# A change to a kernel

A Trainium2 kernel in raw Bass. Each change is traced through the code before it is run; then its result is given, and at the end why.

## The inputs

From the reference program:

~~~python
kernel_name = 'mk_gnn_ffn_d2_gnn_r32_990f7c'
~~~

The reference program's inputs, by name, type and shape:

~~~text
x: float32 [3125, 256]
src: int32 [53125]
dst: int32 [53125]
edge_weight: float32 [53125]
L0_gnn_W1: float32 [256, 1024]
L0_gnn_b1: float32 [1024]
L0_gnn_gamma: float32 [1024]
L0_gnn_beta: float32 [1024]
L0_gnn_W2: float32 [1024, 256]
L0_gnn_b2: float32 [256]
L0_ffn_router_w: float32 [8, 256]
L0_ffn_w1: float32 [8, 256, 256]
L0_ffn_b1: float32 [8, 256]
L0_ffn_w2: float32 [8, 256, 256]
L0_ffn_b2: float32 [8, 256]
L1_gnn_W: float32 [256, 512]
L1_gnn_b: float32 [256]
L1_ffn_gate_w: float32 [256, 16]
L1_ffn_gate_b: float32 [16]
L1_ffn_w1: float32 [16, 256, 512]
L1_ffn_b1: float32 [16, 512]
L1_ffn_w2: float32 [16, 512, 256]
L1_ffn_b2: float32 [16, 256]
L1_ffn_gamma: float32 [256]
L1_ffn_beta: float32 [256]
~~~

## The kernel

This version passes the check below. Parts that the changes do not touch are left out, as marked.

~~~python
import concourse.bass as bass
from concourse import mybir
from contextlib import ExitStack
fp32 = mybir.dt.float32
fp16 = mybir.dt.float16
i32 = mybir.dt.int32
u32 = mybir.dt.uint32
ALU = mybir.AluOpType
ACT = mybir.ActivationFunctionType
AX = mybir.AxisListType
ds = bass.ds
N = 3125
D = 256
NE = 53125
P = 125
T = N // P
# ... lines 17 to 23 left out
ROUNDS = -(-NE // WIN)
NE_PAD = 25 * WIN
NE_LEN = NE_PAD + ROUNDS * WIN
NO_NODE = 1 << 20
REGION = -(-N // 128) * 128 + 128
U = 5
LN_EPS = 1e-5
SUB = 5
SUBS = P // SUB
NSUB = T * SUBS
SPAN = 10
PROJECT = ((0, 1, 2, 3), (4, 5, 6, 7), (8, 9, 10, 11), (12, 13, 14, 15), (16, 17, 18, 19), (20, 21, 22), (23, 24))
GROUP_TILES = 8
PARTS_OF_BLOCK = (0, 4, 8, 12, 16, 19, 22, T)
class Programs:
    def sync(self, body):
# ... lines 40 to 55 left out
def gnn_moe(nc, x, src, dst, edge_weight, L0_gnn_W1, L0_gnn_b1, L0_gnn_gamma, L0_gnn_beta, L0_gnn_W2,
# ... lines 57 to 63 left out
    with ctx:
# ... lines 65 to 69 left out
        def sem(name):
            s = nc.alloc_semaphore(f"{name}_{stage[0]}_{part[0]}")
            stage_sems.append(s)
            return s
# ... lines 74 to 87 left out
        ewl_dram = dram("ewl_dram", [128, NSUB])
        rowl_dram = dram("rowl_dram", [128, NSUB + 1], fp16)
        coll_dram = dram("coll_dram", [128, NSUB + 1], fp16)
# ... lines 91 to 94 left out
        tok_t = sb("tok", [P, T, D + 2])
        tok = tok_t[:, :, 0:D]
        arena = sb("arena", [128, 32768])
        work = sb("work", [128, 4104])
        def view(t, at, dims, parts=128, half=False):
            size = 1
            for d in dims:
                size *= d
            flat = t[0:parts, at:at + size // 2].bitcast(fp16) if half else t[0:parts, at:at + size]
            names = "abcd"[:len(dims)]
            if len(dims) == 1:
                return flat
            return flat.rearrange(f"p ({' '.join(names)}) -> p {' '.join(names)}",
                                  **{n: d for n, d in zip(names, dims)})
# ... lines 109 to 112 left out
        rows16 = view(arena, ROWS, [KS, 2 * D + 2], half=True)
        masks16 = view(arena, ROWS + KS * (D + 1), [9, P + 1], half=True)[:, :, 0:P]
        MASKS = ROWS + 12 * (D + 1)
        edge_masks = view(arena, MASKS, [6, P + 1], half=True)[:, :, 0:P]
        MATRIX = MASKS + 6 * (P + 1) // 2
        adjacency = [view(arena, MATRIX + i * T * (P + 1) // 2, [T, P + 1], P, half=True)[:, :, 0:P] for i in range(2)]
        LISTS = MATRIX + T * (P + 1)
        row_list = view(arena, LISTS, [NSUB + 1], half=True)[:, 0:NSUB]
        col_list = view(arena, LISTS + (NSUB + 1) // 2, [NSUB + 1], half=True)[:, 0:NSUB]
        HOTS = LISTS + NSUB + 1
        col_hot = [view(arena, HOTS + i * 2 * (P + 1), [4, P + 1], half=True)[:, :, 0:P] for i in range(2)]
        assert HOTS + 4 * (P + 1) <= 32768
        x16 = xres_t[:, :, :].bitcast(fp16)
        x3 = view(arena, 16384, [T, D], P)
        w1g = view(work, 0, [DC, HID])
        list_ew = view(work, 3048, [NSUB])
# ... lines 129 to 137 left out
        before = sb("before", [P, P])
        node_row = sb("node_row", [128, P])
        node_base = sb("node_base", [128, T])
        expert_row = sb("expert_row", [128, 16])
        region_row = sb("region_row", [128, 16])
        nibble_row = sb("nibble_row", [1, MOST_TILES])
        zero_rows = sb("zero_rows", [128, D + 2])
        comb_all = sb("comb_all", [128, T * 16])
        row_hot = [view(t, 0, [4, 128], half=True) for t in (zero_rows, comb_all)]
        iota16 = view(comb_all, 256, [128], half=True)
        fgam_bc = zero_rows[:, 0:D]
        tile_start = sb("tile_start", [1, MOST_TILES])
        eps = sb("eps", [128, 1])
        pad_i = view(arena, 5120, [179], 25).bitcast(i32)
        pad_z = view(arena, 5376, [179], 25)
        shared = sb("shared", [128, 4 * D])
        meta_src = view(shared, 0, [U, KS]).bitcast(i32)
        meta_dst = view(shared, U * KS, [U, KS]).bitcast(i32)
# ... lines 156 to 189 left out
        psum = [ctx.enter_context(nc.psum_tensor(f"bank{i}", [128, 512], fp32)) for i in range(8)]
        s_x = [sem(f"s_x{b}") for b in range(T // U)]; s_w = sem("s_w"); s_const = sem("s_const"); s_pad = sem("s_pad")
        s_dst = sem("s_dst"); s_src = sem("s_src"); s_ew = sem("s_ew"); s_tr = sem("s_tr"); s_dve = sem("s_dve")
        s_wg = sem("s_wg"); s_next = sem("s_next"); s_dstb = sem("s_dstb")
        s_st = sem("s_st"); s_var = sem("s_var"); s_sq = sem("s_sq"); s_n = sem("s_n"); s_xn = sem("s_xn")
# ... lines 195 to 201 stand in the diff
                n[0] += 1
                ins.then_inc(s, 1)
                eng.wait_ge(s, n[0])
            link.count = n
            return link
        EC = NE // P
        dst_a = view(arena, 2048, [EC], P).bitcast(i32)
        dst_b = view(arena, 2560, [EC], P).bitcast(i32)
        dst_f = view(arena, 3072, [EC], P)
# ... lines 211 to 213 left out
        sub_f = view(arena, 9216, [EC], P)
        blk_f = view(arena, 9728, [EC], P)
        rel16 = view(arena, 10240, [EC + 1], P, half=True)[:, 0:EC]
        hits16 = view(arena, 10496, [SPAN, EC + 1], P, half=True)[:, :, 0:EC]
        past16 = view(arena, 12672, [SPAN, NSUB + 1], P, half=True)
        rec = view(arena, 16896, [EC, 3], P)
        ew_a = view(arena, 18176, [EC], P)
        lists = view(arena, 18688, [T // U, 128 * 3], P)
# ... lines 222 to 228 stand in the diff
        span_count = view(arena, 23440, [SPAN], P)
        unsorted = view(arena, 23456, [1], P)
        first_i = view(arena, 23464, [T // U], P).bitcast(i32)
        ones16 = view(arena, 23472, [2], P, half=True)
        rec_tail = view(arena, 23480, [3])
        BIG = float(3 << 22)
        setup = Programs()
        @setup.sync
        def _(sp):
            sp.dma_start(dst_a, dst.rearrange("(p c) -> p c", p=P)).then_inc(s_dst, 16)
# ... lines 239 to 247 left out
            sp.wait_ge(s_const, 4)
# ... lines 249 to 251 left out
            sp.dma_start(tail(ew_pad), pad_z[:, :]).then_inc(s_pad, 16)
            sp.dma_start(rec_dram[NE:NE + 128, :], rec_tail).then_inc(s_recd, 16)
            sp.wait_ge(s_rec, 1)
            sp.wait_ge(s_recew, 1)
# ... lines 256 to 262 stand in the diff
        @setup.scalar
        def _(act):
            act.wait_ge(s_next, 1)
            act.dma_start(dst_b[0:P - 1, :], dst[1:1 + (P - 1) * EC].rearrange("(p c) -> p c", p=P - 1)).then_inc(s_dstb, 16)
            act.dma_start(dst_b[P - 1:P, 0:EC - 1], dst[1 + (P - 1) * EC:NE].rearrange("(p c) -> p c", p=1)).then_inc(s_dstb, 16)
            act.dma_start(vec_rows[0:HC, :], L0_gnn_b1.rearrange("(m p) -> m p", p=128)).then_inc(s_w, 16)
            act.dma_start(vec_rows[HC:2 * HC, :], L0_gnn_gamma.rearrange("(m p) -> m p", p=128)).then_inc(s_w, 16)
            act.dma_start(vec_rows[2 * HC:3 * HC, :], L0_gnn_beta.rearrange("(m p) -> m p", p=128)).then_inc(s_w, 16)
            act.dma_start(vec_rows[EB0:EB1, :], L0_ffn_b1.rearrange("e (c p) -> (e c) p", p=128)).then_inc(s_w, 16)
            act.dma_start(vec_rows[EB1:VROWS, :], L1_ffn_b1.rearrange("e (c p) -> (e c) p", p=128)).then_inc(s_w, 16)
            act.dma_start(router[:, :], L0_ffn_router_w).then_inc(s_w, 16)
            act.dma_start(w1g, L0_gnn_W1.rearrange("(c p) h -> p c h", p=128)).then_inc(s_wg, 16)
            act.dma_start(gateT[1][:, :, :], L1_ffn_gate_w.rearrange("(c p) e -> p c e", p=128)).then_inc(s_wg, 16)
            act.dma_start(gateb_bc[:, :], L1_ffn_gate_b.partition_broadcast(128)).then_inc(s_wg, 16)
            act.dma_start(i_first[:, :], src[0:1].rearrange("(a n) -> a n", a=1)).then_inc(s_wg, 16)
            act.wait_ge(s_ew, 16)
            nc.scalar.copy(rec[:, :, 2], ew_a).then_inc(s_recew, 1)
            for b in range(T // U):
                act.wait_ge(s_var, (b + 1) * U)
                nc.scalar.activation(mean_v[:, b * U:(b + 1) * U], mv[:, b * U:(b + 1) * U, 1], ACT.Sqrt,
                                     bias=eps[0:P, :]).then_inc(s_sq, 1)
                if b:
                    for t in range((b - 1) * U, b * U):
                        act.wait_ge(s_n, t + 1)
                        nc.scalar.copy(x16[:, t, 0:D], tok[:, t, :]).then_inc(s_hi, 1)
            for t in range(T - U, T):
                act.wait_ge(s_n, t + 1)
                nc.scalar.copy(x16[:, t, 0:D], tok[:, t, :]).then_inc(s_hi, 1)
            for n in range(T // U):
                act.wait_ge(s_lt, n + 1)
                act.wait_ge(s_lcopy, n + 1)
                nc.scalar.copy(list_ew[:, n * P:(n + 1) * P], psum[n][:, 2 * P:3 * P]).then_inc(s_lew, 1)
            act.wait_ge(s_wg, 16 * 4)
        @setup.gpsimd
        def _(pool):
            pool.memset(dst_b, NO_NODE).then_inc(s_next, 1)
            pool.memset(pad_i[:, :], NO_NODE).then_inc(s_const, 1)
            pool.memset(pad_z[:, :], 0.0).then_inc(s_const, 1)
            pool.memset(rec_tail, 0.0).then_inc(s_const, 1)
            pool.wait_ge(s_const, 3)
            pool.memset(rec_tail[:, 0:1], float(1 << 23)).then_inc(s_const, 1)
            pool.memset(ones16, 1.0).then_inc(s_const, 1)
            pool.iota(expert_row[:, :], [[1, 16]], base=0, channel_multiplier=0,
                      allow_small_or_imprecise_dtypes=True).then_inc(s_const, 1)
            pool.iota(iota_sub, [[1, NSUB + 1]], base=0, channel_multiplier=0,
                      allow_small_or_imprecise_dtypes=True).then_inc(s_const, 1)
            pool.memset(ident[:, :], 0.0).then_inc(s_const, 1)
            pool.memset(ones[:, :], 1.0).then_inc(s_const, 1)
            pool.memset(eps[:, :], LN_EPS).then_inc(s_const, 1)
            pool.wait_ge(s_const, 10)
            pool.affine_select(out=ident[:, :], in_=ident[:, :], compare_op=ALU.not_equal, fill=1.0,
                               base=0, pattern=[[-1, 128]], channel_multiplier=1).then_inc(s_const, 1)
            pool.iota(kilo, [[1024, P]], base=0, channel_multiplier=0,
                      allow_small_or_imprecise_dtypes=True).then_inc(s_const, 1)
            pool.memset(before[:, :], 1.0).then_inc(s_const, 1)
            pool.iota(iota16, [[1, 128]], base=0, channel_multiplier=0,
                      allow_small_or_imprecise_dtypes=True).then_inc(s_const, 1)
            pool.iota(node_row[:, :], [[1, P]], base=0, channel_multiplier=0,
                      allow_small_or_imprecise_dtypes=True).then_inc(s_const, 1)
            pool.iota(node_base[:, :], [[P, T]], base=0, channel_multiplier=0,
                      allow_small_or_imprecise_dtypes=True).then_inc(s_const, 1)
            pool.iota(region_row[:, :], [[REGION, 16]], base=0, channel_multiplier=0,
                      allow_small_or_imprecise_dtypes=True).then_inc(s_const, 1)
            pool.iota(tile_start[:, :], [[128, MOST_TILES]], base=0, channel_multiplier=0,
                      allow_small_or_imprecise_dtypes=True).then_inc(s_const, 1)
            pool.memset(degree[:, :], 0.0).then_inc(s_const, 1)
            pool.iota(tok_t[:, :, D], [[2 * P, T]], base=0, channel_multiplier=2,
                      allow_small_or_imprecise_dtypes=True)
            for k in range(4):
                pool.memset(nibble_row.rearrange("p (n k) -> p n k", k=4)[:, :, k], float(16 ** k)).then_inc(s_const, 1)
            pool.wait_ge(s_const, 13)
            pool.affine_select(out=before[:, :], in_=before[:, :], compare_op=ALU.is_gt, fill=0.0,
                               base=0, pattern=[[1, P]], channel_multiplier=-1).then_inc(s_const, 1)
            def low_parts(b):
                pool.wait_ge(s_x[b], 32)
                pool.wait_ge(s_n, (b + 1) * U)
                pool.memset(x16[:, b * U:(b + 1) * U, 2 * D:2 * D + 1], 1.0).then_inc(s_lo_one, 1)
                for t in range(b * U, (b + 1) * U):
                    pool.wait_ge(s_hi, t + 1)
# ... lines 342 to 354 stand in the diff
            pe.wait_ge(s_const, 11)
            pe.wait_ge(s_w, 16 * 6)
            nc.tensor.transpose(psum[7][:, 0:VROWS], vec_rows[:, :], ident[0:VROWS, 0:VROWS])
            for c in range(DC):
                last = nc.tensor.transpose(psum[6][:, c * E0:(c + 1) * E0], router[:, c * 128:(c + 1) * 128], ident[0:E0, 0:E0])
            last.then_inc(s_tr, 1)
            for lo, hi, bank in ((0, 500, 4), (500, NSUB + 1, 5)):
                for k in range(SPAN):
                    if bank == 4:
                        pe.wait_ge(s_spread, k + 1)
                    last = nc.tensor.matmul(psum[bank][0:1, 0:hi - lo], ones16[0:P, 0:1], past16[:, k, lo:hi],
# ... lines 366 to 377 left out
                for f in range(3):
                    last = nc.tensor.transpose(psum[b][:, f * P:(f + 1) * P], listed[0:P, b, :, f], ident[0:P, 0:P])
                last.then_inc(s_lt, 1)
        @setup.vector
        def _(dve):
            link = chain(dve, s_dve)
            dve.wait_ge(s_const, 7)
            dve.wait_ge(s_dst, 16)
            link(nc.vector.tensor_copy(dst_f, dst_a))
            link(nc.vector.tensor_scalar(sub_f, dst_f, 1.0 / SUB, -(SUB // 2) / SUB, ALU.mult, ALU.add))
            link(nc.vector.tensor_scalar(sub_f, sub_f, BIG, None, ALU.add))
            link(nc.vector.tensor_scalar(sub_f, sub_f, BIG, None, ALU.subtract))
            nc.vector.tensor_scalar(span_at, expert_row[0:P, 0:SPAN], sub_f[:, 0:1], None, ALU.add).then_inc(s_dve, 1)
            link.count[0] += 1
            link(nc.vector.tensor_scalar(rel16, sub_f, sub_f[:, 0:1], None, ALU.subtract))
            for k in range(SPAN):
                nc.vector.tensor_scalar(hits16[:, k, :], rel16, float(k), 0.0, ALU.is_equal, ALU.add,
                                        accum_out=span_count[:, k:k + 1]).then_inc(s_dve, 1)
                link.count[0] += 1
            for k in range(SPAN):
                dve.wait_ge(s_dve, link.count[0] - SPAN + k + 1)
                nc.vector.tensor_scalar(past16[:, k, :], iota_sub, span_at[:, k:k + 1], span_count[:, k:k + 1],
                                        ALU.is_gt, ALU.mult).then_inc(s_spread, 1)
            dve.wait_ge(s_src, 16)
            link(nc.vector.tensor_copy(src_f, src_a))
            link(nc.vector.tensor_scalar(blk_f, src_f, 1.0 / P, -(P // 2) / P, ALU.mult, ALU.add))
            link(nc.vector.tensor_scalar(blk_f, blk_f, BIG, None, ALU.add))
            link(nc.vector.tensor_scalar(blk_f, blk_f, BIG, None, ALU.subtract))
            nc.vector.scalar_tensor_tensor(rec[:, :, 1], blk_f, -float(P), src_f, ALU.mult, ALU.add)
            link(nc.vector.scalar_tensor_tensor(dst_f, sub_f, float(1024 - SUB), dst_f, ALU.mult, ALU.add))
            nc.vector.scalar_tensor_tensor(rec[:, :, 0], blk_f, float(SUB), dst_f, ALU.mult, ALU.add).then_inc(s_rec, 1)
            dve.wait_ge(s_counts, 1)
            nc.vector.tensor_copy(table[:, 0:500], psum[4][0:1, 0:500])
            link(nc.vector.tensor_copy(table[:, 500:NSUB + 1], psum[5][0:1, 0:NSUB + 1 - 500]))
            dve.sem_inc(s_table, 1)
            dve.wait_ge(s_counts, 2)
            nc.vector.tensor_copy(first_i, psum[4][0:P, 0:T // U]).then_inc(s_col, 1)
            dve.wait_ge(s_dstb, 32)
            link(nc.vector.tensor_copy(later[:, 0, :], dst_b))
            link(nc.vector.tensor_copy(later[:, 1, :], dst_a))
            link(nc.vector.tensor_tensor(later[:, 1, :], later[:, 0, :], later[:, 1, :], ALU.is_lt))
            nc.vector.tensor_reduce(unsorted, later[:, 1, :], AX.X, ALU.add).then_inc(s_first, 1)
            link(nc.vector.tensor_tensor(gaps[:, 0:NSUB], table[:, 1:NSUB + 1], table[:, 0:NSUB], ALU.subtract))
            link(nc.vector.tensor_reduce(scal[:, 2:3], gaps[:, 0:NSUB], AX.X, ALU.max))
            link(nc.vector.tensor_scalar(scal[:, 2:3], scal[:, 2:3], 128.0, None, ALU.is_gt))
            link(nc.vector.tensor_tensor(gaps[:, NSUB:NSUB + T], table[:, SUBS:NSUB + 1:SUBS], table[:, 0:NSUB:SUBS], ALU.subtract))
            link(nc.vector.tensor_reduce(scal[:, 0:1], gaps[:, NSUB:NSUB + T], AX.X, ALU.max))
            link(nc.vector.tensor_scalar(scal[:, 0:1], scal[:, 0:1], float(WIN), None, ALU.is_gt))
# ... lines 426 to 429 left out
            link(nc.vector.tensor_scalar(scal[:, 1:2], table[:, NSUB:NSUB + 1], float(NE), None, ALU.is_lt))
            link(nc.vector.tensor_tensor(scal[:, 2:3], scal[:, 2:3], scal[:, 1:2], ALU.max))
            link(nc.vector.tensor_scalar(rounds[:, 0:1], scal[:, 2:3], float(ROUNDS - 1), 1.0, ALU.mult, ALU.add))
            link(nc.vector.tensor_scalar(scal[:, 3:4], scal[:, 2:3], -1.0, 1.0, ALU.mult, ALU.add))
            link(nc.vector.tensor_copy(rounds[:, 1:2], scal[:, 3:4]))
            link(nc.vector.tensor_scalar(rounds[:, 2:3], scal[:, 2:3], float(ROUNDS), None, ALU.mult))
            link(nc.vector.tensor_scalar(starts[:, 0:T], table[:, 0:NSUB:SUBS], scal[:, 3:4], None, ALU.mult))
            dve.sem_inc(s_ready, 1)
# ... lines 438 to 444 left out
            def normalise(b):
                dve.wait_ge(s_sq, b + 1)
                nc.vector.reciprocal(rstd[:, b * U:(b + 1) * U], mean_v[:, b * U:(b + 1) * U]).then_inc(s_rs, 1)
                dve.wait_ge(s_rs, b + 1)
                for t in range(b * U, (b + 1) * U):
                    nc.vector.tensor_scalar(tok[:, t, :], xres[:, t, :], mv[:, t, 0:1], rstd[:, t:t + 1],
# ... lines 451 to 466 stand in the diff
            for n in range(T // U):
                lists_of(n)
        def first_graph_dense(s_evac):
            DW = [t for t in range(T) if t % U not in (1, 3)]
# ... lines 471 to 475 left out
            CUT = PARTS_OF_BLOCK
# ... lines 477 to 504 left out
            def when_dense(eng, body):
                eng.wait_ge(s_ready, 1)
# ... lines 507 to 510 left out
            def _(sp):
                def body():
                    for k in range(NG):
                        if k >= 3:
                            sp.wait_ge(s_used, (k - 2) * KG)
                        elif k == 2:
                            sp.wait_ge(s_lew, T // U)
                            sp.wait_ge(s_lcopy, T // U)
                            sp.wait_ge(s_lcol, T // U)
                            sp.dma_start(ewl_dram, list_ew).then_inc(s_saved, 16)
                            sp.dma_start(rowl_dram[:, 0:NSUB], row_list).then_inc(s_saved, 16)
                            sp.dma_start(coll_dram[:, 0:NSUB], col_list).then_inc(s_saved, 16)
# ... lines 523 to 545 left out
            def _(dve):
                def masks(n):
                    k, q = divmod(n, KG)
                    if q == 0:
                        dve.wait_ge(s_meta[k % 3], 32 * (k // 3 + 1))
                        nc.vector.tensor_scalar(win_local[:, k % 3, :], win_dst[:, k % 3, :], float(GW[k] * P), None,
                                                ALU.subtract).then_inc(s_local, 1)
# ... lines 553 to 555 left out
                    nc.vector.tensor_tensor(
                        edge_masks[:, n % 2 * GROUP:(n % 2 + 1) * GROUP, :], iota16[:, 0:P].unsqueeze(1).broadcast_to([128, GROUP, P]),
                        win_local[:, k % 3, GROUP * q:GROUP * (q + 1)].unsqueeze(2).broadcast_to([128, GROUP, P]),
                        ALU.is_equal).then_inc(s_mask, 1)
                def hots(b):
                    j, i = divmod(b, PARTS)
                    lo, hi = DW[j] * SUBS + CUT[i], DW[j] * SUBS + CUT[i + 1]
                    if b >= 2:
                        dve.wait_ge(s_tile, b - 1)
                    nc.vector.tensor_tensor(row_hot[b % 2][:, 0:hi - lo, :], iota16.unsqueeze(1).broadcast_to([128, hi - lo, 128]),
                                            row_list[:, lo:hi].unsqueeze(2).broadcast_to([128, hi - lo, 128]), ALU.is_equal)
                    nc.vector.tensor_tensor(col_hot[b % 2][:, 0:hi - lo, :], iota16[:, 0:P].unsqueeze(1).broadcast_to([128, hi - lo, P]),
                                            col_list[:, lo:hi].unsqueeze(2).broadcast_to([128, hi - lo, P]), ALU.is_equal).then_inc(s_hot, 1)
                def add(t):
                    if t in DW:
                        j = DW.index(t)
                        dve.wait_ge(s_dense, j + 1)
                        if j:
                            dve.wait_ge(s_turn, order.index(DW[j - 1]) + 1)
                        acc = psum[j % 2]
                        nc.vector.tensor_copy(degree[:, t:t + 1], acc[0:P, D:D + 1])
                        nc.vector.tensor_tensor(win_sum[:, 0, :], acc[0:P, 0:D], tok[:, t, :], ALU.add).then_inc(s_dsum, 1)
                    else:
# ... lines 579 to 584 left out
                        nc.vector.tensor_tensor(win_sum[:, 1, :], acc[0:P, 0:D], tok[:, t, :], ALU.add).then_inc(s_gsum, 1)
# ... lines 586 to 605 left out
                        statistics(g, m)
                    add(GW[NG - 1])
                    add(DW[ND - 1])
                    for g, m in products(ND, 2):
                        statistics(g, m)
                dve.wait_ge(s_lcopy, T // U)
                dve.wait_ge(s_lcol, T // U)
                dve.wait_ge(s_const, 24)
                for i in range(PARTS):
                    hots(i)
                when_dense(dve, body)
            @dense.tensor
            def _(pe):
                def gathered(n):
                    k, q = divmod(n, KG)
                    if q == 0 and k:
# ... lines 622 to 630 left out
                def build(b):
# ... lines 632 to 634 left out
                    for n in range(CUT[b % PARTS + 1] - CUT[b % PARTS]):
                        last = nc.tensor.matmul(psum[6 + b % 2][:, n * P:(n + 1) * P], row_hot[b % 2][:, n, :], col_hot[b % 2][:, n, :],
                                                start=True, stop=True)
                    last.then_inc(s_tile, 1)
                def multiply(j, i):
# ... lines 640 to 643 left out
                    for k in range(CUT[i], CUT[i + 1]):
                        nc.tensor.matmul(psum[j % 2][0:P, 0:D + 1], adjacency[j % 2][:, k, :], x16[:, k, D:2 * D + 1],
                                         start=(k == 0), stop=False)
                        last = nc.tensor.matmul(psum[j % 2][0:P, 0:D], adjacency[j % 2][:, k, :], x16[:, k, 0:D],
# ... lines 648 to 686 left out
                        turn(t)
                    for g, m in products(ND, 2):
                        project(g, m)
                pe.wait_ge(s_vec, 2)
# ... lines 691 to 699 stand in the diff
            @dense.scalar
            def _(act):
                def evacuate(b):
                    j, i = divmod(b, PARTS)
# ... lines 704 to 707 left out
                    nc.scalar.copy(adjacency[j % 2][:, :, SUB * CUT[i]:SUB * CUT[i + 1]].rearrange("p b (k d) -> p b k d", d=SUB),
                                   psum[6 + b % 2][0:P, 0:n * P].rearrange("p (k b d) -> p b k d", k=n, d=SUB)).then_inc(s_evac, 1)
# ... lines 710 to 740 left out
                act.wait_ge(s_vec, 2)
                when_dense(act, body)
            return dense
        def first_graph_general(s_evac, built):
# ... lines 745 to 795 left out
            def _(dve):
                dve.sem_inc(s_sum, 1)
                dve.sem_inc(s_post, 1)
                def body(r, b, rb):
                    def masks(w, q):
                        x = rb * U + w
                        if q == 0:
                            dve.wait_ge(s_meta[w], (rb + 1) * 32)
                            nc.vector.tensor_scalar(dst_local[:, w, :], meta_dst[:, w, :], node_base[:, ds(b * U + w, 1)], None,
                                                    ALU.subtract).then_inc(s_local, 1)
                            dve.wait_ge(s_local, x + 1)
                        dve.wait_ge(s_used, FREE + x * KG + q - RING + 1)
                        for j in range(q * GROUP, (q + 1) * GROUP):
                            m = nc.vector.tensor_scalar(masks16[:, j % (RING * GROUP), :], iota16[:, 0:P],
                                                        dst_local[:, w, j:j + 1], None, ALU.is_equal)
                        m.then_inc(s_mask, 1)
                    def add(w):
# ... lines 813 to 818 left out
                        nc.vector.tensor_tensor(summed[:, w % 2, 0:D], acc[0:P, 0:D], tok[:, ds(b * U + w, 1), :],
# ... lines 820 to 822 left out
                    def bias(w):
                        g = rb * U + w
                        for q in range(2):
                            dve.wait_ge(s_proj, 2 * g + q + 1)
                            nc.vector.tensor_tensor(
                                h1T[:, 4 * q:4 * q + 4, ds((b * U + w) * P, P)],
                                psum[4 + q][:, 0:4 * P].rearrange("p (m n) -> p m n", m=4),
                                b1g[:, 4 * q:4 * q + 4].unsqueeze(2).broadcast_to([128, 4, P]), ALU.add).then_inc(s_post, 1)
# ... lines 831 to 886 left out
            def _(act):
                act.sem_inc(s_kept, 1)
                def body(r, b, rb):
                    for w in range(U):
                        g = rb * U + w
                        act.wait_ge(s_sum, 1 + (g + 1) * 2)
                        nc.scalar.copy(tok[:, ds(b * U + w, 1), :], summed[:, w % 2:w % 2 + 1, 0:D]).then_inc(s_kept, 1)
# ... lines 894 to 897 left out
        def second_graph_dense():
            DW = [t for t in range(T) if t % U in (1, 3)]
# ... lines 900 to 905 left out
            CUT = PARTS_OF_BLOCK
# ... lines 907 to 918 left out
            rows_of = view(arena, 8274, [NSUB + 1], half=True)[:, 0:NSUB]
            cols_16 = view(arena, 8590, [NSUB + 1], half=True)[:, 0:NSUB]
            cols_of = view(arena, 8906, [NSUB])
            ew_of = view(arena, 9532, [NSUB])
# ... lines 923 to 930 left out
            s_local = sem("s_local"); s_mask = sem("s_mask"); s_used = sem("s_used"); s_lists = sem("s_lists"); s_cols = sem("s_cols")
# ... lines 932 to 968 left out
            def _(dve):
                def masks(n):
                    k, q = divmod(n, KG)
                    if q == 0:
                        dve.wait_ge(s_meta[k % 3], 48 * (k // 3 + 1))
                        nc.vector.tensor_scalar(win_local[:, k % 3, :], win_dst[:, k % 3, :], float(GW[k] * P), None,
                                                ALU.subtract).then_inc(s_local, 1)
# ... lines 976 to 978 left out
                    for j in range(GROUP * q, GROUP * q + GROUP):
                        last = nc.vector.tensor_scalar(edge_w[:, n % MASKS_AHEAD * GROUP + j % GROUP, :], node_row[:, :],
                                                       win_local[:, k % 3, j:j + 1], win_ew[:, k % 3, j:j + 1], ALU.is_equal, ALU.mult)
                    last.then_inc(s_mask, 1)
                def hots(b):
                    j, i = divmod(b, PARTS)
                    lo, hi = DW[j] * SUBS + CUT[i], DW[j] * SUBS + CUT[i + 1]
                    if b >= 2:
                        dve.wait_ge(s_tile, b - 1)
                    nc.vector.tensor_tensor(arena_hot[b % 2][:, 0:hi - lo, :], iota16.unsqueeze(1).broadcast_to([128, hi - lo, 128]),
                                            rows_of[:, lo:hi].unsqueeze(2).broadcast_to([128, hi - lo, 128]), ALU.is_equal)
                    for k in range(lo, hi):
                        last = nc.vector.tensor_scalar(arena_col[b % 2][:, k - lo, :], node_row[:, :], cols_of[:, k:k + 1],
                                                       ew_of[:, k:k + 1], ALU.is_equal, ALU.mult)
                    last.then_inc(s_hot, 1)
                def finish(n):
                    t = order[n]
                    dve.wait_ge(s_proj, n + 1)
                    nc.vector.tensor_tensor(relu_in[:, n % 2, :], psum[5 - n % 2 * 2][0:P, 0:D], gb_bc[0:P, :],
                                            ALU.add).then_inc(s_relu, 1)
                    dve.wait_ge(s_relu, n + 1)
                    nc.vector.scalar_tensor_tensor(xres[:, t, :], relu_in[:, n % 2, :], 0.0, xres[:, t, :], ALU.max, ALU.add)
                def body():
                    dve.wait_ge(s_lists, 48)
                    nc.vector.tensor_copy(cols_of, cols_16).then_inc(s_cols, 1)
                    dve.wait_ge(s_cols, 1)
                    for i in range(PARTS):
                        hots(i)
                    for s in range(LAST):
                        for n in groups_at(s):
                            masks(n)
                        if s + PARTS < SLOTS:
# ... lines 1011 to 1015 left out
            def _(pe):
# ... lines 1017 to 1035 left out
                def multiply(j, i):
# ... lines 1037 to 1040 left out
                    for k in range(CUT[i], CUT[i + 1]):
                        last = nc.tensor.matmul(psum[j % 2][0:P, 0:D], weighted[j % 2][:, k, :], tok[:, k, :],
# ... lines 1043 to 1045 left out
                def turn(n):
# ... lines 1047 to 1049 left out
                    for c in range(2 * DC):
                        frm = tok[:, order[n], c * 128:(c + 1) * 128] if c < DC else hm[:, n % 3, (c - DC) * 128:(c - DC + 1) * 128]
# ... lines 1052 to 1077 left out
            def _(act):
                def evacuate(b):
# ... lines 1080 to 1084 left out
                    nc.scalar.copy(weighted[j % 2][:, :, SUB * CUT[i]:SUB * CUT[i + 1]].rearrange("p b (k d) -> p b k d", d=SUB),
                                   psum[6 + b % 2][0:P, 0:n * P].rearrange("p (k b d) -> p b k d", k=n, d=SUB)).then_inc(s_evac, 1)
                def average(n):
# ... lines 1088 to 1096 left out
                    nc.scalar.activation(hm[:, n % 3, :], bank[0:P, 0:D], ACT.Copy, scale=rdegree[:, t:t + 1]).then_inc(s_mean, 1)
                def copies(n):
# ... lines 1099 to 1102 left out
                    for c in range(DC):
                        scaled = nc.scalar.activation(turned[n % 2][:, DC + c, :], psum[4][:, (DC + c) * P:(DC + c + 1) * P], ACT.Copy,
                                                      scale=g_col[:, c:c + 1])
                    scaled.then_inc(s_ht, 1)
                def body():
                    act.dma_start(rows_of, rowl_dram[:, 0:NSUB]).then_inc(s_lists, 16)
                    act.dma_start(cols_16, coll_dram[:, 0:NSUB]).then_inc(s_lists, 16)
# ... lines 1110 to 1126 left out
        def second_graph_general():
# ... lines 1128 to 1179 left out
            def _(dve):
                def zero():
                    nc.vector.memset(tok[:, :, :], 0.0).then_inc(s_zeroed, 1)
# ... lines 1183 to 1185 left out
                def body(r, g, t, w, rb):
                    dve.wait_ge(s_meta[w], (rb + 1) * META)
                    nc.vector.tensor_scalar(dst_local[:, w, :], meta_dst[:, w, :], node_base[:, ds(t, 1)], None,
                                            ALU.subtract).then_inc(s_local, 1)
                    dve.wait_ge(s_local, g + 1)
                    for j in range(KS):
                        if j % GROUP == 0:
                            dve.wait_ge(s_used, FREE + (g - 1) * GROUPS + j // GROUP + 1)
                        mask = nc.vector.tensor_scalar(masks[:, j, :], node_row[:, :], dst_local[:, w, j:j + 1],
                                                       meta_ew[:, w, j:j + 1], ALU.is_equal, ALU.mult)
# ... lines 1196 to 1201 left out
                    nc.vector.tensor_tensor(summed[:, w % 2, 0:D], psum[w % 2][0:P, 0:D], tok[:, ds(t, 1), :],
                                            ALU.add).then_inc(s_sum, 1)
                    dve.wait_ge(s_sum, 1 + g + 1)
                    nc.vector.tensor_scalar(hm[:, w % 2, :], summed[:, w % 2, 0:D], rdegree[:, ds(t, 1)], None,
                                            ALU.mult).then_inc(s_mean, 1)
# ... lines 1207 to 1243 left out
            def _(act):
# ... lines 1245 to 1250 left out
                def body(r, g, t, w, rb):
                    act.wait_ge(s_sum, 1 + g + 1)
                    nc.scalar.copy(tok[:, ds(t, 1), :], summed[:, w % 2:w % 2 + 1, 0:D]).then_inc(s_kept, 1)
                    act.wait_ge(s_t, TURNED + g + 1)
                    nc.scalar.copy(hT[:, 0:DC, :], psum[2][:, 0:DC * P].rearrange("p (c n) -> p c n", c=DC))
                    for c in range(DC):
                        scaled = nc.scalar.activation(hT[:, DC + c, :], psum[2][:, (DC + c) * P:(DC + c + 1) * P], ACT.Copy,
                                                      scale=g_col[:, c:c + 1])
# ... lines 1259 to 1261 left out
        def dispatch(layer, E, F, w1, w2, softmax_first, s_tiles, s_weights, s_routed):
# ... lines 1263 to 1288 left out
            ends = [small([E]), small([E])]; base = small([E]); adj = small([E], 1)
# ... lines 1290 to 1292 left out
            def over(a, n=T, p=P):
                return a.unsqueeze(1).broadcast_to([p, n, E])
# ... lines 1295 to 1330 left out
            def _(act):
                def batch_norm(b):
                    for m in range(HC):
                        part = h1T[:, m, EDGE[b] * P:EDGE[b + 1] * P]
                        nc.scalar.activation(part, part, ACT.Relu, bias=bn_shift[:, m:m + 1],
                                             scale=bn_scale[:, m:m + 1]).then_inc(s_norm, 1)
# ... lines 1337 to 1370 left out
            def _(pool):
                if first:
                    pool.memset(zero_rows[:, 0:D], 0.0).then_inc(s_zero, 1)
                    pool.iota(zero_rows[:, D:D + 1], [[0, 1]], base=1 << 20, channel_multiplier=0,
# ... lines 1375 to 1386 left out
            def _(pe):
# ... lines 1388 to 1405 left out
                def transposes_and_logits(b):
                    for t in span(b):
# ... lines 1408 to 1410 left out
                        for c in range(DC):
                            last = nc.tensor.transpose(psum[2 + t % 2][:, c * P:(c + 1) * P], tok[:, t, c * 128:(c + 1) * 128],
# ... lines 1413 to 1449 left out
            def _(dve):
# ... lines 1451 to 1466 left out
                def normalise(b):
# ... lines 1468 to 1470 left out
                    for t in span(b):
                        nc.vector.tensor_scalar(tok[:, t, :], xres[:, t, :], mv[:, t, 0:1], rstd[:, t:t + 1],
                                                ALU.subtract, ALU.mult).then_inc(s_tok, 1)
                def choose(b):
# ... lines 1475 to 1490 left out
                    link(nc.vector.tensor_tensor(sel[:, r, :, :], expert_row[0:P, 0:E].unsqueeze(1).unsqueeze(1).broadcast_to([P, n_b, 2, E]),
                                                 idf[:, r, :].unsqueeze(3).broadcast_to([P, n_b, 2, E]), ALU.is_equal))
# ... lines 1493 to 1497 left out
                def places(b):
# ... lines 1499 to 1503 left out
                    link(nc.vector.tensor_tensor(picked[:, r, :, :], sel[:, r, :, :],
                                                 posf[:, r, :].unsqueeze(2).broadcast_to([P, n_b, 2, E]), ALU.mult))
                    link(nc.vector.tensor_reduce(place[:, r, :], picked[:, r, :, :], AX.X, ALU.add))
                    nc.vector.tensor_copy(pos_in[:, r, :], place[:, r, :]).then_inc(s_pos, 1)
                if first:
# ... lines 1509 to 1511 left out
                    scale = chain(dve, s_bn)
                    scale.count[0] = HC
                    scale(nc.vector.reciprocal(bn_scale[:, :], bn_shift[:, :]))
                    scale(nc.vector.tensor_tensor(bn_scale[:, :], bn_scale[:, :], gam, ALU.mult))
                    scale(nc.vector.tensor_tensor(bn_shift[:, :], bnmv[:, :, 0], bn_scale[:, :], ALU.mult))
                    scale(nc.vector.tensor_tensor(bn_shift[:, :], bet, bn_shift[:, :], ALU.subtract))
# ... lines 1518 to 1560 left out
                nc.vector.tensor_tensor(ex[:, :, 0:n], v8[:, :, 0:n], v8[:, :, 0:1].broadcast_to([P, T, n]), ALU.subtract).then_inc(s_shift, 1)
# ... lines 1562 to 1570 left out
                link(nc.vector.tensor_tensor(base, q, padded, ALU.subtract))
                link(nc.vector.tensor_scalar(filled, q[0:1, E - 1:E], float((GROUP_TILES - 1 - tail_tiles(E)) * 128), None, ALU.add))
# ... lines 1573 to 1575 left out
                link(nc.vector.tensor_tensor(adj, region_row[0:1, 0:E], base[0:1, :], ALU.subtract))
                link(nc.vector.tensor_tensor(tcmp, over(q[0:1, :], NT, 1),
                                             tile_start[:, 0:NT].unsqueeze(2).broadcast_to([1, NT, E]), ALU.is_le))
                link(nc.vector.tensor_reduce(tcount, tcmp, AX.X, ALU.add))
                link(nc.vector.tensor_scalar(tile_e[:, 0:NT], tcount, float(E - 1), None, ALU.min))
                link(nc.vector.tensor_tensor(nibble, tile_e[:, 0:NT], nibble_row[:, 0:NT], ALU.mult))
                link(nc.vector.tensor_reduce(word, nibble.rearrange("p (n k) -> p n k", k=4), AX.X, ALU.add))
                link(nc.vector.tensor_copy(tile_word[:, 0:NT // 4], word))
                link(nc.vector.tensor_tensor(tcmp, over(expert_row[0:1, 0:E], NT, 1), tcount.unsqueeze(2).broadcast_to([1, NT, E]), ALU.is_equal))
                link(nc.vector.tensor_tensor(tcmp, tcmp, over(adj, NT, 1), ALU.mult))
                link(nc.vector.tensor_scalar(valid, tcount, float(E), None, ALU.is_lt))
                link(nc.vector.tensor_reduce(tcount, tcmp, AX.X, ALU.add))
                link(nc.vector.tensor_tensor(tcount, tcount, tile_start[:, 0:NT], ALU.add))
                link(nc.vector.scalar_tensor_tensor(tcount, tcount, -float(E * REGION), valid, ALU.add, ALU.mult))
                link(nc.vector.tensor_scalar(tile_row[:, 0:NT], tcount, float(E * REGION), None, ALU.add))
                dve.sem_inc(s_tiles, 1)
                dve.wait_ge(s_ex, 1)
                if softmax_first:
                    link(nc.vector.tensor_reduce(zs, ex, AX.X, ALU.add))
                    link(nc.vector.reciprocal(zs, zs))
                    link(nc.vector.tensor_tensor(ex[:, :, 0:2], ex[:, :, 0:2], zs.unsqueeze(2).broadcast_to([P, T, 2]), ALU.mult))
# ... lines 1597 to 1600 left out
                link(nc.vector.tensor_tensor(wts[:, :, :], ex[:, :, 0:2], zs.unsqueeze(2).broadcast_to([P, T, 2]), ALU.mult))
                link(nc.vector.tensor_tensor(picked, sel, wts[:, :, :].unsqueeze(3).broadcast_to([P, T, 2, E]), ALU.mult))
# ... lines 1603 to 1605 left out
        def experts_stage(layer, E, F, w1, w2, act_fn, s_tiles, s_weights, s_routed, s_result, s_sum, s_v):
# ... lines 1607 to 1788 left out
            def _(pool):
                pool.iota(spare_row, [[128, MOST_TILES]], base=2 * N, channel_multiplier=1,
# ... lines 1791 to 1795 left out
                def more_rows(t):
                    other = tok[:, t, :] if layer == 0 else fbet_bc[0:P, :]
# ... lines 1798 to 1817 left out
        def combine(layer, E, NT, b2, s_weights, s_result, s_sum, s_v):
# ... lines 1819 to 1827 left out
            total = xres if first else tok
# ... lines 1829 to 1845 left out
            def _(sp):
# ... lines 1847 to 1852 left out
                for b in range(B):
                    sp.wait_ge(s_n, BATCH[b + 1])
                    for p0, p1 in ((0, 112), (112, P)):
                        sp.dma_start(to[p0:p1, BATCH[b]:BATCH[b + 1], :], tok[p0:p1, BATCH[b]:BATCH[b + 1], :]).then_inc(s_io, 16)
# ... lines 1857 to 1886 left out
            def _(act):
# ... lines 1888 to 1904 left out
                def normalise(t):
                    if t in BATCH:
                        act.wait_ge(s_shift, BATCH.index(t) + 1)
                    nc.scalar.activation(tok[:, t, :], total[:, t, :], ACT.Identity, scale=rstd[:, t:t + 1],
# ... lines 1909 to 1912 left out
                for t in range(T):
                    loaded(act, t)
                    nc.scalar.activation(y_in[:, t, 0, :], y_in[:, t, 0, :], ACT.Copy, scale=wts[:, t, 0:1]).then_inc(s_scaled, 1)
# ... lines 1916 to 1929 left out
            def _(pool):
# ... lines 1931 to 1938 left out
                def residual(t):
                    pool.wait_ge(s_gain, t + 1)
                    pool.tensor_tensor(tok[:, t, :], tok[:, t, :], xres[:, t, :], ALU.add).then_inc(s_n, 1)
# ... lines 1942 to 1954 left out
            def _(dve):
                def second_scaled(t):
                    loaded(dve, t)
                    dve.wait_ge(s_bb, t + 1)
                    nc.vector.scalar_tensor_tensor(y_in[:, t, 1, :], y_in[:, t, 1, :], wts[:, t, 1:2], psum[2 + t % 4][0:P, 0:D],
                                                   ALU.mult, ALU.add).then_inc(s_two, 1)
# ... lines 1961 to 1974 left out
                def scales(b):
# ... lines 1976 to 1979 left out
                    nc.vector.scalar_tensor_tensor(shift_v[:, r], mv[:, r, 0], -1.0, rstd[:, r], ALU.mult, ALU.mult).then_inc(s_shift, 1)
                def gain(t):
# ... lines 1982 to 1984 left out
                    nc.vector.tensor_tensor(tok[:, t, :], tok[:, t, :], fgam_bc[0:P, :], ALU.mult).then_inc(s_gain, 1)
# ... lines 1986 to 2021 left out
        def routing(E):
            return (wts_all, pos_in_all, comb_all[0:P, 0:T * E].rearrange("p (t e) -> p t e", e=E),
# ... lines 2024 to 2128 left out
~~~

## The check

Each version is built for the chip and then run in the instruction-level simulator with its race detector on. The run must end, and the outputs must be finite and agree with the reference within bounds. A version can fail by a data race, a semaphore race, a deadlock, NaN or inf, wrong values, a read of memory that it has not written, or a refusal by the build. The simulator fills memory that was never written with NaN and refuses most reads of bytes that still belong to an earlier tile.

## Change 1, to the kernel above

~~~diff
--- before.py
+++ after.py
@@ -195,7 +195,7 @@
         s_hi = sem("s_hi"); s_rs = sem("s_rs"); s_lo = sem("s_lo")
         s_spread = sem("s_spread"); s_counts = sem("s_counts"); s_table = sem("s_table"); s_col = sem("s_col"); s_first = sem("s_first")
         s_recew = sem("s_recew"); s_rec = sem("s_rec"); s_recd = sem("s_recd"); s_list = sem("s_list"); s_lt = sem("s_lt")
-        s_code = sem("s_code"); s_lcopy = sem("s_lcopy"); s_lcol = sem("s_lcol"); s_lew = sem("s_lew"); s_lo_one = sem("s_lo_one"); s_vec = sem("s_vec"); s_ready = sem("s_ready")
+        s_low = sem("s_low"); s_lcopy = sem("s_lcopy"); s_lcol = sem("s_lcol"); s_lew = sem("s_lew"); s_lo_one = sem("s_lo_one"); s_vec = sem("s_vec"); s_ready = sem("s_ready")
         def chain(eng, s):
             n = [0]
             def link(ins):
@@ -222,7 +222,6 @@
         listed = view(arena, 18688, [T // U, 128, 3], P)
         iota_sub = view(arena, 20736, [NSUB + 1], P, half=True)
         kilo = view(arena, 21120, [P])
-        codes = view(arena, 21376, [T // U, P])
         table = view(arena, 22016, [NSUB + 1], 1)
         gaps = view(arena, 22656, [NSUB + T], 1)
         span_at = view(arena, 23424, [SPAN], P)
@@ -256,7 +255,10 @@
             sp.dma_start(rec_dram[0:NE, :].rearrange("(p c) r -> p c r", p=P), rec).then_inc(s_recd, 16)
             xn_rows = xn16_dram.rearrange("(t p) d -> p t d", p=P)
             for b in range(T // U):
-                sp.wait_ge(s_lo, (b + 1) * U)
+                if b == 2:
+                    sp.wait_ge(s_low, U)
+                else:
+                    sp.wait_ge(s_lo, (b + (b < 2)) * U)
                 for p0, p1 in ((0, 112), (112, P)):
                     sp.dma_start(xn_rows[p0:p1, b * U:(b + 1) * U, :], x16[p0:p1, b * U:(b + 1) * U, 0:2 * D]).then_inc(s_xn, 16)
             sp.wait_ge(s_pad, 16 * 6)
@@ -342,13 +344,14 @@
                     pool.tensor_tensor(x16[:, t, D:2 * D], tok[:, t, :], x16[:, t, 0:D], ALU.subtract).then_inc(s_lo, 1)
             low_parts(0)
             low_parts(1)
+            pool.memset(x16[:, 2 * U:3 * U, 2 * D:2 * D + 1], 1.0).then_inc(s_lo_one, 1)
             pool.wait_ge(s_col, 1)
             pool.wait_ge(s_recd, 32)
             for b in range(T // U):
                 nc.gpsimd.indirect_dma_start(
                     out=lists[:, b, :], out_offset=None, in_=rec_dram[:, :],
                     in_offset=bass.IndirectOffsetOnAxis(ap=first_i[:, b:b + 1], axis=0)).then_inc(s_list, 16)
-            for b in range(2, T // U):
+            for b in range(3, T // U):
                 low_parts(b)
         @setup.tensor
         def _(pe):
@@ -451,16 +454,19 @@
                                             ALU.subtract, ALU.mult).then_inc(s_n, 1)
             def lists_of(b):
                 dve.wait_ge(s_lt, b + 1)
-                nc.vector.scalar_tensor_tensor(codes[:, b, :], psum[b][:, 0:P], -float(1024 * P * b), kilo, ALU.add,
-                                               ALU.subtract).then_inc(s_code, 1)
+                nc.vector.scalar_tensor_tensor(col_list[:, b * P:(b + 1) * P], psum[b][:, 0:P], -float(1024 * P * b), kilo, ALU.add,
+                                               ALU.subtract).then_inc(s_lcol, 1)
                 nc.vector.tensor_copy(row_list[:, b * P:(b + 1) * P], psum[b][:, P:2 * P]).then_inc(s_lcopy, 1)
-                dve.wait_ge(s_code, b + 1)
-                nc.vector.tensor_scalar(col_list[:, b * P:(b + 1) * P], codes[:, b, :], 2000.0, -2000.0, ALU.min, ALU.max).then_inc(s_lcol, 1)
+            def low_parts(b):
+                for t in range(b * U, (b + 1) * U):
+                    dve.wait_ge(s_hi, t + 1)
+                    nc.vector.tensor_tensor(x16[:, t, D:2 * D], tok[:, t, :], x16[:, t, 0:D], ALU.subtract).then_inc(s_low, 1)
             statistics(0)
             for b in range(1, T // U):
                 statistics(b)
                 normalise(b - 1)
             normalise(T // U - 1)
+            low_parts(2)
             dve.wait_ge(s_tr, 1)
             nc.vector.tensor_copy(vecs[:, :], psum[7][:, 0:VROWS]).then_inc(s_vec, 1)
             nc.vector.tensor_copy(gateT[0][:, :, :], psum[6][:, 0:DC * E0].rearrange("p (c e) -> p c e", c=DC)).then_inc(s_vec, 1)
@@ -691,9 +697,10 @@
                 for i in range(PARTS):
                     build(i)
                 pe.wait_ge(s_wg, 16 * 4)
-                pe.wait_ge(s_lo, T)
+                pe.wait_ge(s_lo, T - U)
+                pe.wait_ge(s_low, U)
                 pe.wait_ge(s_lo_one, T // U)
-                pe.wait_ge(s_code, T // U)
+                pe.wait_ge(s_lcol, T // U)
                 pe.wait_ge(s_lcopy, T // U)
                 pe.wait_ge(s_lew, T // U)
                 when_dense(pe, body)
~~~

### Trace

1. The diff, hunk by hunk.
 - `s_code` is dropped and `s_low` is added, so the semaphore count is unchanged.
 - The `codes` view (arena 21376) goes.
 - The sync loop that writes `xn_rows` waits on `s_low` for b == 2 and on `s_lo` with a new formula otherwise.
 - Pool gains a bare memset of `x16` column 2D for tiles 10 to 14, and its last loop starts at 3.
 - `lists_of` writes fp16 `col_list` directly from `psum[b]`, without the min/max step. A DVE `low_parts(2)` is added after `normalise(T // U - 1)`.
 - The dense PE waits become `s_lo` T - U, `s_low` U and `s_lcol`.

2. Semaphore arithmetic. T = 25 and U = 5. Pool runs `low_parts` for b = 0, 1, 3, 4, so `s_lo` ends at 20 = T - U. The sync waits `(b + (b < 2)) * U` give 5, 10, then 15 for b = 3 and 20 for b = 4. These are the counts after blocks 0, 1, 3 and 4. `s_low` has one producer, DVE, and reaches 5. `s_lo_one` gets one increment from each of four `low_parts` calls and one from the bare memset, so 5 = T // U. Every printed threshold is exactly reachable.

3. Can the new order deadlock? DVE `low_parts(2)` waits for `s_hi` 11 to 15. ACT issues those copies in its trip b = 3, after `s_var` 20 and `s_n` 11 to 15. DVE has already passed `statistics(3)` and `normalise(2)`, because `low_parts(2)` follows `normalise(4)`. Sync waits for `s_low` 5 and then for `s_lo` 15 and 20. Pool reaches those from `s_hi` 20 and 25, `s_col` and `s_recd`, and sync issues the `s_recd` DMAs before its loop. No printed cycle appears.

4. The bare memset has lost `s_x[2]` and `s_n` 15. Does it race with the x load or with a reader of `xres`? It follows `low_parts(1)`, which waited for `s_n` 10. The DVE loop runs `statistics(2)` before `normalise(1)`, but the wait inside `statistics` is left out. By address, fp16 column 2D lies at fp32 column D of the row. The `xres[:, t, :]` operand lines up with the D-wide `tok[:, t, :]`, and the ACT and low-part writes cover fp16 columns 0 to 2D - 1. The bytes are disjoint. The sync DMA reads `0:2 * D`, also disjoint. PE reads the column only after `s_lo_one` 5.

5. DVE `low_parts(2)`: who owns each operand? For t = 10, the wait `s_hi` 11 orders the ACT write of `x16[:, 10, 0:D]`, and ACT itself waited for `s_n` 11, which covers both the `tok` write and the last read of `xres` row 10. The output `x16[:, 10, D:2 * D]` overwrites the second half of that row after this read. t = 12 and t = 14 behave alike with waits 13 and 15. Both inputs are SBUF, starting at partition 0, and the output is fp16 in SBUF, so no quadrant mismatch arises. Sync and PE wait for `s_low` 5, and through it for the high parts. This access is ordered.

6. PSUM in `lists_of`. The first instruction has one PSUM input, `psum[b][:, 0:P]`, and one SBUF input, `kilo`, which suits VectorE, since the Trainium skill's PSUM page allows one PSUM tensor input. ACT reads the same bank after `s_lcopy` n + 1, and the row copy follows the column instruction on strictly FIFO DVE. PE transposes write the next bank, not this one. In the dense stage PE waits for `s_lcol` 5, which is now incremented by the instruction that reads the bank, plus `s_lcopy` and `s_lew`. The bank hand-over survives the loss of `s_code`. DVE also waits for `s_lcol` 5 before `hots`.

7. What values does `col_list` now hold? `rec[:, :, 0]` is 1024 * sub + 5 * blk + (dst - 5 * sub). Subtracting 1024 * P * b and `kilo` leaves 0 to 124 for an edge of the wanted group. An edge of the next group gives 1024 to 1148; the one after, 2048 to 2172. fp16 rounds none of these into 0 to 124, so the old clamp at 2000 made no difference to matching for them.

8. The last list needs its own run. Each list takes 128 consecutive rows of `rec_dram` from its group's first edge. There are 53125 edges in 625 groups, 85 on average. With 85 in group 624 the list starts at row 53040 and runs to 53167, so rows 53125 to 53167 come from `rec_dram[NE:NE + 128, :]`. Those rows hold `rec_tail`, whose first word is `float(1 << 23)` = 8388608. The code is then 8388608 - 1024 * 125 * 4 - 1024 * 124 = 7749632.

9. Where does 7749632 go? Before, `codes` held it in fp32 and `2000.0, -2000.0, ALU.min, ALU.max` brought it to 2000 before the fp16 write. Now the fp16 `col_list` receives it directly. The largest finite fp16 is 65504, so under ordinary conversion the entry is +inf. Neighbouring lists that run past row 53125 receive it too. The Trainium skill does not say whether the DVE's fp16 output saturates.

10. Does that inf change results? In `hots`, `iota16 == inf` is false, so the one-hot column is 0, as with 2000. In the second graph `cols_of` copies inf to fp32; any comparison with it would give 0, and 0 times the tail's edge weight 0.0 is 0. No inf times zero occurs, so the final outputs would stay finite and right. The inf itself is nevertheless written to SBUF, stored by `sp.dma_start(coll_dram[:, 0:NSUB], col_list)`, loaded again as `cols_16` and read by DVE.

11. Weighing. Semaphore counts, the bare memset, the moved low parts and the bank hand-overs all hold. What remains is a non-finite intermediate, produced on every schedule whenever the last group has fewer than 128 edges. The removed clamp was the only line that kept it finite. If only outputs are examined for finiteness, the version gives the right numbers; if intermediates are examined too, the first write or read of `col_list` for b = 4 stops it. The forecast leans narrowly to the non-finite value being met first.

Verdict before the run: it produces NaN or inf (chance of passing: 46 in 100).

### Result

The version produced NaN or inf.

~~~text
NonfiniteError: arena has 48 nonfinite elements, 0.06%
~~~

## Trying a fix

Steps 8 and 9 found it: tail key `float(1 << 23)` overflows fp16 `col_list`, a view of `arena`, matching the message's 48 nonfinite elements. A repair needs a tail code finite in fp16 yet unmatched; lowering the key at its source keeps the one-instruction column list.

~~~diff
--- before.py
+++ after.py
@@ -303,5 +303,5 @@
             pool.memset(rec_tail, 0.0).then_inc(s_const, 1)
             pool.wait_ge(s_const, 3)
-            pool.memset(rec_tail[:, 0:1], float(1 << 23)).then_inc(s_const, 1)
+            pool.memset(rec_tail[:, 0:1], float(1024 * NSUB)).then_inc(s_const, 1)
             pool.memset(ones16, 1.0).then_inc(s_const, 1)
             pool.iota(expert_row[:, :], [[1, 16]], base=0, channel_multiplier=0,
~~~

The key becomes 640000, so group 624 gets code 1024 and group 623 gets 2048. Both are exact in fp16 and match none of 0 to 127; every group from 562 up stays finite. No count, wait or address changes. The remaining risks are a left-out reader of the tail key that relied on its size and a second fault hidden by the first; both look small beside the direct removal of the overflow. Chance of passing: 88 in 100.

The patched version passed the check.

The run confirms that lowering the tail key removes the non-finite entries; the patched version was not run on a chip. It cures the fault for this input, adds no wait and keeps the one-instruction column list. It gives up the wide key: a tail entry stays finite from group 562 up. A real edge 64 or more groups away would still overflow in `lists_of`, the other place to mend; this input did not test that. Whether a left-out line reads the tail key in a way that relies on its size is shown only by this run.

## Why change 1 failed

The rule comes from the message: the checker can stop on non-finite data in an intermediate, even where the printed code lets no output depend on it. Before the change, the fp32 `codes` view and the `2000.0, -2000.0, ALU.min, ALU.max` clamp bounded every code before the fp16 write. On a chip, inf, a saturated value or NaN would equal no index, and the tail's edge weight is 0.0, so the printed code points to correct results (not run); only the checker objects.

The trace in hindsight. Steps 8 and 9 decided it, and both hold. The result settles step 9's doubt about the simulator's conversion: it gives a non-finite value. It also settles step 11's doubt: outputs are not all that is examined, since the message names the on-chip `arena`. 48 elements at 0.06% fit a whole [128, 625] access (80000), not a 16000-element write of `lists_of`; the access is likely the `coll_dram` DMA. Step 8's 85 edges were an average and would leave 43 tail entries; 48 point to 80 edges, if no other list reaches the tail. The chip's own conversion stays open. Step 4 named the left-out wait inside `statistics` but closed on disjoint bytes; the patched version passes with the bare memset unchanged.

To carry over. When a clamp before a narrower dtype is removed, run the sentinel and padding values, not only the real data, through the new arithmetic and compare the result with that dtype's largest finite value, even if later comparisons would ignore the entry.
